# A change to a kernel

A Trainium2 kernel in raw Bass. Each change is traced through the code before it is run; then its result is given, and at the end why.

## The inputs

The reference program's inputs, by name, type and shape:

~~~text
x: float32 [12500, 256]
src: int32 [200000]
dst: int32 [200000]
edge_weight: float32 [200000]
L0_gnn_W: float32 [2, 4, 256, 32]
L0_gnn_b: float32 [2, 4, 32]
L0_gnn_att: float32 [1, 4, 64]
L0_gnn_scale: float32 [2, 4, 32]
L0_gnn_offset: float32 [2, 4, 32]
L1_gnn_W_msg: float32 [512, 256]
L1_gnn_b_msg: float32 [256]
L1_gnn_W_upd: float32 [512, 256]
L1_gnn_b_upd: float32 [256]
L1_gnn_gamma: float32 [256]
L1_gnn_beta: float32 [256]
~~~

## The kernel

This version passes the check below. Parts that the changes do not touch are left out, as marked.

~~~python
import concourse.bass as bass
from concourse import mybir
from contextlib import ExitStack
f32 = mybir.dt.float32
i32 = mybir.dt.int32
bf16 = mybir.dt.bfloat16
ALU = mybir.AluOpType
ACT = mybir.ActivationFunctionType
AX = mybir.AxisListType
N = 12500
E = 200000
NT = 98
NP = 49
# ... lines 14 to 16 left out
CROWS = 1664
NS = 1664
NGT = NS // 4
NG = 407
NC = 13
NB = 100
LANES = 125
COLS = 16
CAP = 48
PW = 5 * CAP + 2
# ... lines 27 to 49 stand in the diff
U_EDGE = {"u0": 12, "u1": 12}
U_ROOT = 2 + 16
# ... lines 52 to 55 left out
FIRSTS = [(2, c0, min(c0 + 4, NC)) for c0 in range(0, NC, 4)]
TABS = [(kind, c0, min(c0 + 4, NC)) for kind in range(2) for c0 in range(0, NC, 4)]
# ... lines 58 to 120 left out
def gnn(nc, x, xT, src, dst, srcB, dstB, ewB, dst0, W0, b0, att, scale, offset, Wm, bm, Wu, bu, gam, bet, cst, out):
    ctx = ExitStack()
    with ctx:
        def sb(name, shape, dt=f32):
            return ctx.enter_context(nc.sbuf_tensor(name, shape, dt))
        sems = {}
        def S(name):
            name = SHARED[name][0] if name in SHARED else name
            if name not in sems:
                sems[name] = ctx.enter_context(nc.semaphore("q_" + name))
            return sems[name]
        def base(name):
            return SHARED[name][1] if name in SHARED else 0
        def waitn(e, name, v):
            if not isinstance(v, int) or v > 0:
                e.wait_ge(S(name), v + base(name))
        def dram(name, shape, dt=f32):
            return nc.dram_tensor(name, shape, dt).ap()
        srcT = dram("d_src", (CROWS, 128), i32)
        dstT = dram("d_dst", (CROWS, 128), i32)
# ... lines 141 to 143 left out
        rows_l = d_l.rearrange("(a b) -> a b", b=256)
# ... lines 145 to 152 left out
        d_loc = dram("d_loc", (NS, 128))
        srcF, dstF = (t.rearrange("a b -> (a b)").rearrange("(a b c) -> a b c", b=128, c=1) for t in (srcT, dstT))
        big = sb("big", [128, NT + 1, 256])
# ... lines 156 to 165 left out
        zer = sb("zer", [128, 256])
        flg = sb("flg", [128, 1], i32)
        ident = c[:, C_ID:C_ID + 128]
        iota = c[:, C_IO:C_IO + 128]
        ltri = c[:, C_LT:C_LT + 128]
        ones = sb("ones", [128, 128])
        onesb = sb("onesb", [3, 128], bf16)
        b3 = sb("b3", [3, 3, 256], bf16)
# ... lines 174 to 177 left out
        A = sb("arena", [128, AW])
        small = sb("small", [128, 4, 112])
        wm = sb("wm", [128, 2, 512])
        wut = sb("wut", [128, 2, 256])
        bbt = sb("bbt", [128, 256])
        def carve(buf, start=0):
            at = [start]
            def take(*shape):
                n = 1
                for s in shape:
                    n *= s
                v = buf[:, at[0]:at[0] + n]
                at[0] += n
                assert at[0] <= buf.shape[1], at[0]
                if len(shape) == 1:
                    return v
                names = "abcd"[:len(shape)]
                return v.rearrange(f"p ({' '.join(names)}) -> p {' '.join(names)}",
                                   **{k: s for k, s in zip(names, shape)})
            return take
        PS = [ctx.enter_context(nc.psum_tensor(f"ps{i}", [128, 512], f32)) for i in range(8)]
        s_const, s_w, s_pad, s_tab, s_dl = (S(n) for n in ("const", "w", "pad", "tab", "dl"))
        s_A = S("A")
        s_Ap, s_At, s_tl = (S(n) for n in ("Ap", "At", "tl"))
# ... lines 202 to 208 left out
        def b16(v):
            return v.bitcast(bf16)
# ... lines 211 to 226 stand in the diff
        flat = big[:, :, :].rearrange("p a b -> p (a b)")
        take = carve(flat, 8000 + 3456 + 2 * NC * 128)
        tfp = grid(b16(take(1600)), 2)
        payp = b16(take(8000)).rearrange("p (c a t) -> p c a t", a=5, t=2)
# ... lines 231 to 235 left out
        take = carve(flat)
        OHS = [b16(take((NT * COLS + 32) // 2)) for _ in range(4)]
        LB = [b16(take(NT // 2)) for _ in range(2)]
        PR = [grid(b16(take(NT * COLS // 2)), NT) for _ in range(2)]
        EQ = [grid(b16(take(120)), COLS - 1) for _ in range(2)]
        RK = grid(b16(take(COLS)), 2)
# ... lines 242 to 247 stand in the diff
            return v.rearrange("p c (n t) -> p c n t", t=2)
        take = carve(A)
        padi = take(128).bitcast(i32)
        cnt = take(100)
        before = take(100)
        diag = take(100)
        thr, first, rows, part, lower, flag, wide = (take(1) for _ in range(7))
        ri = take(1).bitcast(i32)
        st, fi, la, nf, bA, bB, dC = (take(100) for _ in range(7))
        st_i, fi_i, la_i, le_i = (take(100).bitcast(i32) for _ in range(4))
        tS, cS, tfl = (take(NC) for _ in range(3))
        cI, tI = (take(NC).bitcast(i32) for _ in range(2))
        dbi = take(100).bitcast(i32)
        dbase = take(100)
        lim, tl, cm, ncnt, nrow, ovA, ovE, ovF, over = (take(1) for _ in range(9))
        offi = [take(1).bitcast(i32) for _ in range(4)]
        nci = take(1).bitcast(i32)
        nri = take(1).bitcast(i32)
        dg, nsr, fsl = (take(100) for _ in range(3))
        tSe, cSe, tfe = (take(NC) for _ in range(3))
# ... lines 268 to 274 stand in the diff
        TS = [take(2, 256) for _ in range(4)]
        UN = take(2, 128)
        srB = take(1600).bitcast(i32)
        dsB = take(1600).bitcast(i32)
        wB = take(1600)
        take = carve(A, 7680)
        gR = take(NC, 256)
        take = carve(A, 7680)
        edge = take(NC, 128)
        past = b16(take(NC * 64))
        take = carve(A, 11008)
# ... lines 286 to 288 left out
        take = carve(A)
# ... lines 290 to 307 left out
        take = carve(A)
# ... lines 309 to 311 left out
        take = carve(tabE[:, :, :, :].rearrange("p a b c -> p (a b c)"))
# ... lines 313 to 324 left out
        take = carve(big[:, :, :].rearrange("p a b -> p (a b)"))
# ... lines 326 to 355 left out
        block = ctx.enter_context(nc.Block())
# ... lines 357 to 359 left out
        def stored_p(e):
            e.wait_ge(S("b_s3"), 16 * NP)
        def stored_b(e):
            stored_own(e)
            stored_p(e)
            e.wait_ge(S("b_s1"), 16 * NP)
            e.wait_ge(S("b_s4"), 16 * NP)
# ... lines 367 to 369 left out
        def unsorted(e, name, body):
            r = e.alloc_register(name)
            e.load([r], flg[0:1, 0:1])
            with e.If_ne(r, 0):
# ... lines 374 to 414 stand in the diff
                    e.dma_start(buf[g % 4][:, :, 0:128 + LASTR],
                                xT.rearrange("(k p) n -> p k n", p=128)[:, :, j * 256:N]).then_inc(S(f"{p}_xt{g % 4}"), 16)
                else:
                    e.dma_start(buf[g % 4], xT.rearrange("(k p) n -> p k n", p=128)[:, :, bass.ds(j * 256, 256)])\
# ... lines 419 to 431 stand in the diff
                if q >= 0:
                    waitn(e, "a_gm", q + 1)
                    e.dma_start(pair(d_t, q), TS[q % 4]).then_inc(S(f"a_ts{q % 4}"), 16)
            drive(e, NP + 3, 4, load, tail=5)
            e.wait_ge(S("tb"), T_TILE)
            e.wait_ge(s_tl, 32)
            e.dma_start(d_tile.rearrange("c p -> p c"), tIe, allow_slow_non_contiguous=True).then_inc(s_tl, 16)
# ... lines 439 to 506 left out
        def _(e):
            e.memset(zer[:, :], 0.0).then_inc(s_pad, 1)
            e.memset(padi, -1).then_inc(s_pad, 1)
            e.memset(ones[:, :], 1.0).then_inc(s_pad, 1)
            e.wait_ge(s_A, A_ROW)
            e.indirect_dma_start(out=row_i[0:NT + 1, :], out_offset=None, in_=dst.rearrange("(p c) -> p c", p=125),
                                 in_offset=bass.IndirectOffsetOnAxis(ap=ri[0:NT + 1, :], axis=0)).then_inc(S("Ar"), 16)
            e.wait_ge(s_tab, 16 * 8)
            e.wait_ge(s_A, A_CHUNK)
            for k, (t, d) in enumerate(((dstF, gD.bitcast(i32)), (srcF, gS.bitcast(i32)))):
# ... lines 517 to 524 stand in the diff
                if not done(j, NB, 3):
                    waitn(e, "s_of", j - 2)
# ... lines 527 to 531 left out
            e.wait_ge(S("s_sc"), 16 * NB)
# ... lines 533 to 535 left out
            for cc in range(NC):
                e.indirect_dma_start(out=gR[:, cc, :], out_offset=None, in_=rows_l,
                                     in_offset=bass.IndirectOffsetOnAxis(ap=cIe[:, cc:cc + 1], axis=0)).then_inc(S(f"tg{cc // 4}"), 16)
# ... lines 539 to 548 left out
            waitn(e, "d_x", NP)
# ... lines 550 to 556 left out
            def slow():
                e.dma_start(uS[0:LANES, :], srcB).then_inc(S("u_l"), 16)
                e.dma_start(uD[0:LANES, :], dstB).then_inc(S("u_l"), 16)
# ... lines 560 to 598 left out
                e.dma_start(WU, Wu.rearrange("(k p) n -> p k n", p=128)).then_inc(S("u_w"), 16)
                e.dma_start(BB, bet.rearrange("(a n) -> a n", a=1).to_broadcast([128, 256])).then_inc(S("u_w"), 16)
# ... lines 601 to 612 left out
                looped(e, NT, final, tail=1)
                e.wait_ge(S("u_o"), 16 * NT)
# ... lines 615 to 624 stand in the diff
                    e.activation(tabS[:, c0 * 32:c1 * 32, :], v, ACT.Copy).then_inc(s_At, 1)
                else:
                    e.activation(tabK[:, c0 * 32:c1 * 32, :], v, ACT.Copy).then_inc(s_At, 1)
            def sort(j, g, i, a):
                h = g % 2
                if not done(j, NB):
                    waitn(e, "s_L", j + 1)
                    waitn(e, "s_pr", j - 1)
                    e.activation(LB[h][0:LANES, :], PS[h][0:LANES, 0:NT], ACT.Copy).then_inc(S("s_lb"), 1)
                    waitn(e, "s_F", j - 1)
                    e.activation(EQ[h][0:LANES], grid(PS[h][0:LANES, 256:496], COLS - 1), ACT.Square).then_inc(S("s_e2"), 1)
                    waitn(e, "s_e2", j + 1)
                    e.activation(EQ[h][0:LANES], EQ[h][0:LANES], ACT.Relu, scale=-1.0, bias=1.0).then_inc(S("s_eq"), 1)
                q = j - 2
                if 0 <= q < NP:
                    waitn(e, "a_re", q + 1)
                    waitn(e, "a_lk", q + 1)
                    for b in range(2):
                        for d in range(4):
                            v = e.activation(TS[q % 4][:, b, 128 + 32 * d:160 + 32 * d], TS[q % 4][:, b, 32 * d:32 * d + 32], ACT.Copy,
                                             scale=sm(q, 16 + 4 * b + d, 1))
                    v.then_inc(S("a_gm"), 1)
                if a:
                    waitn(e, f"a_ts{g}", 16 * uses(i, g, 4, 4))
                    waitn(e, "a_mm", j + 1)
                    e.activation(TS[g % 4][:, :, 0:128], q2(PS[6 + h][:, 0:256]), ACT.Relu).then_inc(S("a_re"), 1)
                if not done(j, NB, 2):
                    waitn(e, "s_run", q)
                    waitn(e, "s_of", q)
                    e.activation(over[0:NT, :], ends[0:NT, q:q + 1], ACT.Relu, scale=-1.0, bias=lim[0:NT, :]).then_inc(S("s_ov"), 1)
                    waitn(e, "s_ov", q + 1)
                    waitn(e, "s_sc", 16 * (q - 3))
                    e.activation(offi[q % 4][0:NT, :], over[0:NT, :], ACT.Identity, scale=-1.0, bias=lim[0:NT, :]).then_inc(S("s_of"), 1)
                    rec = REC[q % 4][0:NT].rearrange("p (r k) -> p r k", k=2)
                    waitn(e, "s_O", q + 1)
# ... lines 660 to 670 stand in the diff
                v = PS[n % 2][:, 0:(c1 - c0) * 128]
                if kind == 0:
                    e.activation(tabD[:, c0 * 32:c1 * 32, :], v.rearrange("p (a b) -> p a b", b=4), ACT.Copy).then_inc(S("ta"), 1)
                else:
                    e.activation(tabE[:, c0 * 32:c1 * 32, 1, :], v.rearrange("p (a b) -> p a b", b=4), ACT.Copy).then_inc(S("ta"), 1)
            e.wait_ge(S("tb"), T_DONE)
            e.activation(iotaP, iota, ACT.Copy).then_inc(S("e_io"), 1)
# ... lines 678 to 684 left out
            def own(j, o):
                if o == 1:
                    waitn(e, "d_mm", j + 1)
                    e.activation(FS(j), FS(j), ACT.Relu).then_inc(S("d_re"), 1)
# ... lines 689 to 695 left out
            def node(p, o):
# ... lines 697 to 706 left out
                if o == 12:
# ... lines 708 to 710 left out
                    for b in range(2):
                        e.activation(XN[:, b, :], X1[p % 2][:, b, :], ACT.Identity,
                                     bias=sb2(p, 104 + b, 1), scale=sb2(p, 102 + b, 1)).then_inc(S("b_nm"), 1)
# ... lines 714 to 744 left out
            def node1(p, o):
                u = UH[p % 3]
                if o == 1:
                    waitn(e, "g_mm", p)
                    waitn(e, "g_tr", p + 1)
                    for b in range(2):
                        a = e.activation(AT[:, 2 * b:2 * b + 2, :], q4(PG[:, :])[:, 2 * b:2 * b + 2, :], ACT.Copy,
                                         scale=has[:, 2 * p + b:2 * p + b + 1])
                    a.then_inc(S("g_at"), 1)
                if o == 4:
                    waitn(e, "g_h", p + 1)
                    e.activation(u, u, ACT.Relu).then_inc(S("g_re"), 1)
# ... lines 757 to 759 left out
                if o == 9:
                    waitn(e, "g_a1", 2 * (p + 1))
                    waitn(e, "g_rn", p + 1)
                    for b in range(2):
                        e.activation(u[:, b, :], u[:, b, :], ACT.Identity,
                                     bias=sm(p, 104 + b, 1), scale=sm(p, 102 + b, 1)).then_inc(S("g_n1"), 1)
# ... lines 766 to 768 left out
                if o == 16:
                    waitn(e, "g_rm", p + 1)
                    for b in range(2):
                        e.activation(u[:, b, :], u[:, b, :], ACT.Identity,
                                     bias=sm(p, 54 + b, 1), scale=sm(p, 52 + b, 1)).then_inc(S("g_n2"), 1)
            for g in range(F_END):
# ... lines 775 to 778 left out
                if g < NG:
                    waitn(e, "f_m", 2 * (g + 1))
                    e.activation(G1[g % 8], G1[g % 8], ACT.Relu).then_inc(S("f_re"), 1)
        @block.tensor
        def _(e):
            e.wait_ge(s_pad, 3)
            e.wait_ge(s_A, A_M)
# ... lines 786 to 802 stand in the diff
            def half(o, t, b, c0, n):
                for k in range(2):
# ... lines 805 to 811 stand in the diff
                    waitn(e, "s_lb", j - 1)
                    t = tfp[0:LANES, j * COLS:j * COLS + COLS, 0]
                    b15 = [LANES, COLS, COLS - 1]
# ... lines 815 to 835 left out
                if a:
                    waitn(e, "a_re", j - 1)
# ... lines 838 to 841 left out
                if not done(j, NB, 2):
                    waitn(e, "s_rec", j - 3)
                    waitn(e, "s_pay", j - 1)
                    for k in range(COLS):
                        for f, n, o in ((0, 2 + 2 * CAP, 0), (2 + 2 * CAP, 2 * CAP, 2), (2 + 4 * CAP, CAP, 2 + CAP)):
# ... lines 847 to 853 stand in the diff
            for cc in range(NC):
                m = e.matmul(PS[6][:, 2 + 2 * cc:4 + 2 * cc], past[0:NT - 1, cc * 128:(cc + 1) * 128], bet2[0:NT - 1, :], start=True, stop=True)
            m.then_inc(S("tp"), 1)
            for n, (kind, c0, c1) in enumerate(TABE):
                if kind == 0:
                    e.wait_ge(S(f"tg{c0 // 4}"), 16 * (c1 - c0))
                wait(e, S("ta"), n - 1)
                for cc in range(c0, c1):
                    m = e.transpose(PS[n % 2][:, (cc - c0) * 128:(cc - c0 + 1) * 128],
# ... lines 863 to 869 stand in the diff
                if o == 0:
                    waitn(e, "d_x", j - 1)
# ... lines 872 to 913 left out
            waitn(e, "b_pq", 3 * NP)
# ... lines 915 to 937 left out
            def node1(p, o):
                if o == 0:
                    waitn(e, "g_h", p)
                    waitn(e, "f_acc", min(LAST_ROW[p], 4 * NG))
                    for b in range(2):
                        for k in range(2):
                            m = e.transpose(PG[:, (2 * b + k) * 128:(2 * b + k + 1) * 128], big[:, 2 * p + b, k * 128:(k + 1) * 128], ident)
                    m.then_inc(S("g_tr"), 1)
# ... lines 946 to 952 stand in the diff
                    m.then_inc(S("g_mm"), 1)
            for g in range(F_END):
# ... lines 955 to 957 left out
            def slow():
# ... lines 959 to 969 left out
                def middle(j, g, i):
# ... lines 971 to 977 left out
                    bias(PS[3][:, 0:256], 1).then_inc(S("ump"), 1)
# ... lines 979 to 981 left out
                def final(j, g, i):
# ... lines 983 to 991 left out
                    bias(PS[5][:, 0:256], 2).then_inc(S("ufp"), 1)
# ... lines 993 to 995 left out
        def _(e):
            n = [0]
            def A1(ins):
# ... lines 999 to 1020 stand in the diff
            P1(e.tensor_copy(iotaB, iota))
            b15 = [128, COLS, COLS - 1]
            P1(e.tensor_tensor(msk, iota[:, 0:COLS - 1].unsqueeze(1).to_broadcast(b15),
                               iota[:, 0:COLS].unsqueeze(2).to_broadcast(b15), ALU.is_ge))
            P1(e.tensor_scalar(msk, msk, 1000.0, None, ALU.mult))
# ... lines 1026 to 1063 stand in the diff
                               accum_out=part[0:NT + 1, :]))
            A1(e.scalar_tensor_tensor(lower[0:NT + 1, :], rows[0:NT + 1, :], 1600.0, part[0:NT + 1, :], ALU.mult, ALU.add))
# ... lines 1066 to 1073 stand in the diff
            A1(e.tensor_scalar(bB[:, 0:NT], dC[:, 0:NT], 127.0, None, ALU.add))
            A1(e.tensor_copy(la_i[:, 0:NT], bB[:, 0:NT]))
            A1(e.tensor_scalar(le_i[:, 0:NT], la_i[:, 0:NT], 7, None, ALU.arith_shift_right))
# ... lines 1077 to 1104 left out
            A1(e.tensor_scalar(fsl[:, 0:NT], c[:, C_IO:C_IO + NT], -16.5, -27.5, ALU.mult, ALU.add))
            A1(e.tensor_tensor(fsl[:, 0:NT], fsl[:, 0:NT], a[:, 0:NT], ALU.add))
            A1(e.tensor_tensor(fsl[:, 0:NT], fsl[:, 0:NT], la[:, 0:NT], ALU.add))
# ... lines 1108 to 1120 stand in the diff
                P1(e.memset(OHS[g][:, NT * COLS:], 0.0))
            assert m[0] == S_PREP
            def sort(j, g, i, a):
# ... lines 1124 to 1129 stand in the diff
                    with nc.allow_low_precision("counts below 256"):
                        e.tensor_reduce(RK[L], grid(PS[2 + h][L, 0:7 * COLS], 7).unsqueeze(2).to_broadcast([LANES, COLS, 2, 7]),
                                        AX.X, ALU.add)\
                         .then_inc(S("s_rk"), 1)
                if not done(j, NB):
                    waitn(e, "s_O", j - 3)
                    b49 = [LANES, COLS, NT // 2, 2]
                    e.tensor_tensor(twos(ohs(OHS[g][L])), iotaB[L, 0:NT].rearrange("p (n t) -> p n t", t=2).unsqueeze(1).to_broadcast(b49),
                                    tfp[L, bass.ds(j * COLS, COLS), :].unsqueeze(2).to_broadcast(b49), ALU.is_equal).then_inc(S("s_oh"), 1)
                if 0 <= q < NP:
                    waitn(e, "a_ar", q)
                    waitn(e, "a_re", q + 1)
# ... lines 1142 to 1149 left out
                if not done(j, NB, 1):
                    waitn(e, "s_F", j - 2)
                    waitn(e, "s_lb", j)
                    e.tensor_tensor(PR[1 - h][L], ohs(OHS[(g - 1) % 4][L]),
                                    LB[1 - h][L, :].unsqueeze(1).to_broadcast([LANES, COLS, NT]), ALU.mult).then_inc(S("s_pr"), 1)
                if 0 <= q < NP:
                    waitn(e, "a_u", q + 1)
                    e.tensor_reduce(bh(sm(q, 0, 8)), h4(UN), AX.X, ALU.add).then_inc(S("a_ar"), 1)
                if not done(j, NB, 2):
# ... lines 1159 to 1161 left out
                    e.tensor_tensor(PAY[h][L, :, 2:PW].rearrange("p c (a n t) -> p c a n t", a=5, t=2),
                                    twos(OHR[L]).unsqueeze(2).to_broadcast(b5),
                                    payp[L, bass.ds((j - 2) * COLS, COLS)].unsqueeze(3).to_broadcast(b5), ALU.mult).then_inc(S("s_pay"), 1)
# ... lines 1165 to 1170 left out
            def T1(ins):
                m[0] += 1
                ins.then_inc(S("tb"), 1)
                e.wait_ge(S("tb"), m[0])
            B = slice(0, NT)
            e.wait_ge(S("s_run"), NB)
# ... lines 1177 to 1185 left out
            e.wait_ge(S("tp"), 1)
# ... lines 1187 to 1189 left out
            e.wait_ge(S("tp"), 2)
# ... lines 1191 to 1197 left out
            T1(e.tensor_reduce(cm[B], made[B], AX.X, ALU.max))
            T1(e.tensor_tensor(ovA[B], run[B], lim[B], ALU.is_gt))
            T1(e.scalar_tensor_tensor(ovs[B, 1:2], cm[B], float(CAP), ovA[B], ALU.is_gt, ALU.add))
# ... lines 1201 to 1211 stand in the diff
                w = sli[:, 0:(c1 - c0) * 128].rearrange("p (a b) -> p a b", b=4)
                T1(e.tensor_scalar(w, v, 14, None, ALU.arith_shift_right))
                T1(e.tensor_scalar(v, v, 16383, None, ALU.bitwise_and))
# ... lines 1215 to 1222 stand in the diff
            e.wait_ge(S("e_io"), 1)
            regs = [e.alloc_register(f"dvt{k}") for k in range(4)]
            def edge0(j, g, i):
# ... lines 1226 to 1230 left out
                if not done(j, NG):
                    e.tensor_tensor(OH[g % 2], iotaP.unsqueeze(1).to_broadcast(b4),
                                    tabE[:, j, 0, :].unsqueeze(2).to_broadcast(b4), ALU.is_equal).then_inc(S("e_oh"), 1)
# ... lines 1234 to 1239 left out
            def own(j, o):
                if o == 2:
# ... lines 1242 to 1244 left out
                    e.tensor_reduce(bh(so(j, 32, 8)), h4(FS(j)), AX.X, ALU.add).then_inc(S("d_hs"), 1)
                    waitn(e, "d_u", j + 1)
                    e.tensor_reduce(bh(so(j, 0, 8)), h4(US), AX.X, ALU.add).then_inc(S("d_ar"), 1)
# ... lines 1248 to 1373 left out
            def node1(p, o):
# ... lines 1375 to 1391 left out
                if o in (8, 15):
# ... lines 1393 to 1395 left out
                    waitn(e, names[1], p + 1)
                    e.scalar_tensor_tensor(sm(p, rn, 2), sm(p, at, 4).rearrange("p (b t) -> p b t", t=2)[:, :, 0], -1.0,
# ... lines 1398 to 1404 stand in the diff
                    e.wait_ge(S("g_x"), 16 * (p + 1))
                    waitn(e, "g_gm", p + 1)
# ... lines 1407 to 1422 left out
            def slow():
# ... lines 1424 to 1440 left out
                def norm(U, buf, to, n, eps):
# ... lines 1442 to 1445 left out
                    def wide(v):
# ... lines 1447 to 1537 left out
def constants():
# ... lines 1539 to 1542 left out
    c[:, C_IO:C_IO + 128] = p[None, :]
    c[:, C_LT:C_LT + 128] = p[None, :] < p[:, None]
# ... lines 1545 to 1550 stand in the diff
    import concourse.bacc as _bacc
    from concourse import mybir as _mybir
# ... lines 1553 to 1570 left out
~~~

## The check

Each version is built for the chip and then run in the instruction-level simulator with its race detector on. The run must end, and the outputs must be finite and agree with the reference within bounds. A version can fail by a data race, a semaphore race, a deadlock, NaN or inf, wrong values, a read of memory that it has not written, or a refusal by the build. The simulator fills memory that was never written with NaN and refuses most reads of bytes that still belong to an earlier tile.

## Change 1, to the kernel above

~~~diff
--- before.py
+++ after.py
@@ -27,23 +27,24 @@
 LROWS = 19
 LC = LROWS * 128
 ZROW = NT * LROWS
-C_ID, C_IO, C_LT, C_PID, C_STEP, C_DUMP = 0, 128, 256, 384, 385, 398
-CW = 399
+C_ID, C_IO, C_LT, C_PID, C_STEP, C_DUMP, C_BIG = 0, 128, 256, 384, 385, 398, 399
+CW = 400
 AW = 12032
 A_M = 3
 A_ROW = A_M + 2
-A_BIAS = A_ROW + 3 + 2 + 15 + 1
-A_CNT = A_BIAS + 4
+A_CNT = A_ROW + 2 + 5 + 4
 A_FLAG = A_CNT + 2
 A_TILE = A_FLAG + 8 + 14 + 2 + 4 + 1
 A_CHUNK = A_TILE + 4
-A_LOC = A_CHUNK + 10
-S_PREP = 9 + 13 + 6 + 2
+A_BIAS = A_CHUNK + 9 + 2 * 5 + 1
+A_LOC = A_BIAS + 1
+P_TILE, P_NODE, P_W1, P_DST, P_W2 = 10, 11, 12, 14, 16
+S_PREP = P_W2 + 2 + 6
 T_ENDS = 5
 T_STEP = T_ENDS + 4
 T_CHUNK = T_STEP + 2
 T_TILE = T_CHUNK + 1
-T_FLAG = T_TILE + 7
+T_FLAG = T_TILE + 7 + 5
 T_FIRST = T_FLAG + 4
 T_DONE = T_FIRST + 12 + 1
 U_KEYS = {"u0": 4, "u1": 3}
@@ -211,16 +212,16 @@
         def grid(v, n):
             return v.rearrange("p (a b) -> p a b", b=n)
         take = carve(big[:, :, :].rearrange("p a b -> p (a b)"))
-        dst_i = take(1600).bitcast(i32)
-        nxt_i = take(1600).bitcast(i32)
-        row_i = take(1600).bitcast(i32)
-        junk = take(1600)
-        junk2 = take(1600)
         brow = take(3, 256)
         bpart = take(3, 256)
         brem = take(3, 256)
         bsum = take(3, 256)
         bbf = take(3, 128).bitcast(bf16)
+        row_i = take(1600).bitcast(i32)
+        junk = take(1600)
+        junk2 = take(1600)
+        tileA = take(1600).bitcast(i32)
+        dst_i = take(1600).bitcast(i32)
         gS = take(NC, 128)
         gD = take(NC, 128)
         g13, h13 = (v[:, 0:NC * NT].rearrange("p (a b) -> p a b", a=NC) for v in (junk, junk2))
@@ -242,6 +243,9 @@
         OHR = grid(b16(take(CAP * COLS // 2)), CAP)
         PAY = [grid(b16(take(COLS * PW // 2)), PW) for _ in range(2)]
         REC = [take(2 * CAP) for _ in range(4)]
+        take(9856 - 9762)
+        take(1600)
+        vt = take(1600)
         def ohs(v):
             return v[:, 0:NT * COLS].rearrange("p (c n) -> p c n", n=NT)
         def twos(v):
@@ -268,7 +272,8 @@
         cIe, tIe = (take(NC).bitcast(i32) for _ in range(2))
         ends = take(NB + 1)
         made = take(NB)
-        acol, dcol, ovs = take(1), take(2), take(2)
+        acol, nxt_i, ovs = take(1), take(1).bitcast(i32), take(2)
+        take(1)
         top = 128 + 100 * 19 + 8 + 9 + 6 + NC * 10 + 2 * NB + 6
         take = carve(A, top)
         XT0 = [take(2, 256) for _ in range(4)]
@@ -374,41 +379,31 @@
                 body()
         @block.sync
         def _(e):
+            e.dma_start(c[:, :], cst).then_inc(s_const, 16)
             e.dma_start(dst_i[0:125, :], dst.rearrange("(p c) -> p c", p=125)).then_inc(s_dl, 16)
-            e.dma_start(nxt_i[0:124, :], dst[1:1 + 124 * 1600].rearrange("(p c) -> p c", p=124)).then_inc(s_dl, 16)
-            e.dma_start(nxt_i[124:125, 0:1599], dst[1 + 124 * 1600:E].rearrange("(a c) -> a c", a=1)).then_inc(s_dl, 16)
-            e.dma_start(nxt_i[124:125, 1599:1600], dst[E - 1:E].rearrange("(a c) -> a c", a=1)).then_inc(s_dl, 16)
-            e.dma_start(c[:, :], cst).then_inc(s_const, 16)
             e.dma_start(srB[0:LANES, :], srcB).then_inc(S("s_in"), 16)
-            e.dma_start(dsB[0:LANES, :], dstB).then_inc(S("s_in"), 16)
-            e.dma_start(wB[0:LANES, :], ewB).then_inc(S("s_in"), 16)
-            e.dma_start(dbi, dst0.rearrange("(a b) -> a b", a=1).to_broadcast([128, 100])).then_inc(S("s_in"), 16)
-            for t, s in ((srcT, src), (dstT, dst)):
+            for n, b in enumerate((b0.rearrange("(a o) h d -> a (o h d)", a=1), bm.rearrange("(a n) -> a n", a=1),
+                                   bu.rearrange("(a n) -> a n", a=1))):
+                e.dma_start(brow[0:3, n, :], b.to_broadcast([3, 256])).then_inc(S("s_br"), 16)
+            e.dma_start(wB[0:LANES, :], ewB).then_inc(S("s_inw"), 16)
+            for t, s in ((dstT, dst), (srcT, src)):
                 e.dma_start(t[0:1562, :], s[0:1562 * 128].rearrange("(a b) -> a b", b=128)).then_inc(s_tab, 16)
                 e.dma_start(t[1562:1563, 0:64], s[1562 * 128:E].rearrange("(a b) -> a b", a=1)).then_inc(s_tab, 16)
             e.wait_ge(s_pad, 3)
-            for t, q in ((srcT, zer[:, 0:128].bitcast(i32)), (dstT, padi)):
+            for t, q in ((dstT, padi), (srcT, zer[:, 0:128].bitcast(i32))):
                 e.dma_start(t[1562:1563, 64:128], q[0:1, 0:64]).then_inc(s_tab, 16)
                 e.dma_start(t[1563:1664, :], q[0:101, :]).then_inc(s_tab, 16)
-            e.dma_start(rows_l[0:14 * 128, :].rearrange("(b p) c -> p b c", p=128),
-                        zer[:, :].unsqueeze(1).to_broadcast([128, 14, 256])).then_inc(S("s_lz"), 16)
-            e.dma_start(rows_l[14 * 128:ZROW + 1, :], zer[0:ZROW + 1 - 14 * 128, :]).then_inc(S("s_lz"), 16)
-            for n, b in enumerate((b0.rearrange("(a o) h d -> a (o h d)", a=1), bm.rearrange("(a n) -> a n", a=1),
-                                   bu.rearrange("(a n) -> a n", a=1))):
-                e.dma_start(brow[0:3, n, :], b.to_broadcast([3, 256])).then_inc(s_w, 16)
+            e.dma_start(dsB[0:LANES, :], dstB).then_inc(S("s_ind"), 16)
+            e.dma_start(dbi, dst0.rearrange("(a b) -> a b", a=1).to_broadcast([128, 100])).then_inc(S("s_ind"), 16)
             for k in range(2):
                 for o in range(2):
                     e.dma_start(w0[:, k, o * 128:(o + 1) * 128].rearrange("p (h d) -> p h d", h=4),
                                 W0[o, :, k * 128:(k + 1) * 128, :].rearrange("h p d -> p h d")).then_inc(s_w, 16)
-            e.dma_start(wm[:, :, 0:256], Wm[0:256, :].rearrange("(k p) n -> p k n", p=128)).then_inc(s_w, 16)
-            e.dma_start(wm[:, :, 256:512], Wm[256:512, :].rearrange("(k p) n -> p k n", p=128)).then_inc(s_w, 16)
             for o in range(2):
                 e.dma_start(attb[:, o * 128:(o + 1) * 128].rearrange("p (h d) -> p h d", h=4),
                             att[0:1, :, o * 32:(o + 1) * 32].to_broadcast([128, 4, 32])).then_inc(s_w, 16)
             e.dma_start(scb[:, :], scale.rearrange("(a o) h d -> a (o h d)", a=1).to_broadcast([128, 256])).then_inc(s_w, 16)
             e.dma_start(ofb[:, :], offset.rearrange("(a o) h d -> a (o h d)", a=1).to_broadcast([128, 256])).then_inc(s_w, 16)
-            e.dma_start(wut[:, :, :], Wu[0:256, :].rearrange("(k p) n -> p k n", p=128)).then_inc(S("w2"), 16)
-            e.dma_start(bbt[:, :], bet.rearrange("(a n) -> a n", a=1).to_broadcast([128, 256])).then_inc(S("w2"), 16)
             def loadt(p, buf, j, g):
                 waitn(e, p + "_mm", j - 3)
                 if known(j, lambda j: j == NP - 1):
@@ -419,13 +414,24 @@
                      .then_inc(S(f"{p}_xt{g % 4}"), 16)
             loadt("a", XT0, 0, 0)
             loadt("a", XT0, 1, 1)
+            e.dma_start(rows_l[0:14 * 128, :].rearrange("(b p) c -> p b c", p=128),
+                        zer[:, :].unsqueeze(1).to_broadcast([128, 14, 256])).then_inc(S("s_lz"), 16)
+            e.dma_start(rows_l[14 * 128:ZROW + 1, :], zer[0:ZROW + 1 - 14 * 128, :]).then_inc(S("s_lz"), 16)
             e.wait_ge(s_A, A_TILE)
             e.dma_start(d_tile.rearrange("c p -> p c"), tI, allow_slow_non_contiguous=True).then_inc(s_tl, 16)
             e.wait_ge(s_tl, 16)
             e.dma_start(trow[:, :], d_tile).then_inc(s_tl, 16)
-            e.wait_ge(s_A, A_LOC)
-            e.dma_start(d_loc.rearrange("(c p) n -> p c n", p=128), gD).then_inc(S("lc"), 16)
+            e.dma_start(wm[:, :, 0:256], Wm[0:256, :].rearrange("(k p) n -> p k n", p=128)).then_inc(s_w, 16)
+            e.dma_start(wm[:, :, 256:512], Wm[256:512, :].rearrange("(k p) n -> p k n", p=128)).then_inc(s_w, 16)
+            e.dma_start(wut[:, :, :], Wu[0:256, :].rearrange("(k p) n -> p k n", p=128)).then_inc(S("w2"), 16)
+            e.dma_start(bbt[:, :], bet.rearrange("(a n) -> a n", a=1).to_broadcast([128, 256])).then_inc(S("w2"), 16)
+            e.dma_start(nxt_i[0:124, :], dst[1600:E].rearrange("(p c) -> p c", c=1600)[:, 0:1],
+                        allow_slow_non_contiguous=True).then_inc(s_dl, 16)
+            e.dma_start(nxt_i[124:125, :], dst[E - 1:E].rearrange("(a c) -> a c", a=1)).then_inc(s_dl, 16)
             def load(j, g, i):
+                if j == 8:
+                    e.wait_ge(s_A, A_LOC)
+                    e.dma_start(d_loc.rearrange("(c p) n -> p c n", p=128), gD).then_inc(S("lc"), 16)
                 if j + 2 < NP:
                     loadt("a", XT0, j + 2, g + 2)
                 q = j - 3
@@ -517,8 +523,6 @@
                 for cc in range(NC):
                     e.indirect_dma_start(out=d[:, cc, :], out_offset=None, in_=t,
                                          in_offset=bass.IndirectOffsetOnAxis(ap=cI[:, cc:cc + 1], axis=1)).then_inc(S(f"Ag{k}"), 16)
-            e.wait_ge(s_w, 16 * 13)
-            e.wait_ge(S("s_prep"), S_PREP)
             e.wait_ge(S("s_lz"), 32)
             def sort(j, g, i, a):
                 h = g % 2
@@ -615,10 +619,24 @@
             unsorted(e, "pool_u", slow)
         @block.scalar
         def _(e):
-            e.wait_ge(s_pad, 3)
-            for n, (kind, c0, c1) in enumerate(TABS + FIRSTS):
+            def doubled(v):
+                return v.unsqueeze(2).to_broadcast([LANES, NB * COLS, 2])
+            e.wait_ge(S("s_inw"), 16)
+            e.activation(payp[0:LANES, :, 1], doubled(wB[0:LANES]), ACT.Copy).then_inc(S("s_pc"), 1)
+            e.wait_ge(S("s_prep"), P_TILE)
+            e.activation(tfp[0:LANES], doubled(tileA[0:LANES]), ACT.Copy).then_inc(S("s_pc"), 1)
+            e.wait_ge(S("s_prep"), P_NODE)
+            e.activation(payp[0:LANES, :, 0], doubled(srB[0:LANES]), ACT.Relu, scale=16384.0, bias=c[0:LANES, C_BIG:C_BIG + 1]).then_inc(S("s_pc"), 1)
+            e.wait_ge(S("s_prep"), P_W1)
+            e.activation(payp[0:LANES, :, 3], doubled(wB[0:LANES]), ACT.Copy).then_inc(S("s_pc"), 1)
+            e.wait_ge(S("s_prep"), P_DST)
+            e.activation(payp[0:LANES, :, 2], doubled(dsB[0:LANES].bitcast(f32)), ACT.Copy).then_inc(S("s_pc"), 1)
+            e.wait_ge(S("s_prep"), P_W2)
+            e.activation(payp[0:LANES, :, 4], doubled(wB[0:LANES]), ACT.Copy).then_inc(S("s_pc"), 1)
+            def block(n):
+                kind, c0, c1 = (TABS + FIRSTS)[n]
                 e.wait_ge(s_Ap, n + 3)
-                v = PS[n % 2][:, 0:(c1 - c0) * 128].rearrange("p (a b) -> p a b", b=4)
+                v = PS[6 + n % 2][:, 0:(c1 - c0) * 128].rearrange("p (a b) -> p a b", b=4)
                 if kind == 0:
                     e.activation(tabN[:, c0 * 32:c1 * 32, :], v, ACT.Copy, scale=-1.0).then_inc(s_At, 1)
                 elif kind == 1:
@@ -660,11 +678,14 @@
                     e.activation(ends[0:NT, q + 1:q + 2], PS[4 + h][0:NT, 0:1], ACT.Identity, bias=ends[0:NT, q:q + 1]).then_inc(S("s_run"), 1)
                     e.activation(rec[:, :, 0], PS[4 + h][0:NT, 2:2 + CAP], ACT.Identity, bias=dbase[0:NT, q:q + 1])
                     e.activation(rec[:, :, 1], PS[4 + h][0:NT, 2 + CAP:2 + 2 * CAP], ACT.Copy).then_inc(S("s_rec"), 1)
+                if 0 <= j - 53 < len(TABS + FIRSTS):
+                    block(j - 53)
             sorting(e, sort)
             e.wait_ge(S("s_sc"), 16 * NB)
             e.wait_ge(S("s_run"), NB)
             e.wait_ge(S("lc"), 16)
-            for t0 in range(0, 55, 11):
+            e.wait_ge(s_Ap, 2 + len(TABS + FIRSTS))
+            for t0 in (0, 11, 22, 55, 66):
                 e.activation(big[:, t0:t0 + 11, :], zer[:, :].unsqueeze(1).to_broadcast([128, 11, 256]), ACT.Copy).then_inc(S("e_z"), 1)
             for n, (kind, c0, c1) in enumerate(TABE):
                 e.wait_ge(S("tp"), n + 3)
@@ -786,17 +807,17 @@
             e.matmul(PS[6][0:NT + 1, 0:1], before[0:125, 0:NT + 1], ones[0:125, 0:1], start=True, stop=True).then_inc(s_Ap, 1)
             e.wait_ge(s_const, 16)
             e.wait_ge(s_A, A_CNT)
-            e.matmul(PS[7][:, 0:NT + 1], ones[0:NT + 1, :], diag[0:NT + 1, 0:NT + 1], start=True, stop=True)
-            e.matmul(PS[7][:, NT + 1:NT + 2], ones[0:125, :], flag[0:125, :], start=True, stop=True).then_inc(s_Ap, 1)
-            for n, (kind, c0, c1) in enumerate(TABS + FIRSTS):
-                if c0 == 0 and kind < 2:
-                    e.wait_ge(s_A, (A_LOC, A_LOC + 1)[kind])
+            e.matmul(PS[7][:, 0:NT + 1], ones[0:NT + 1, :], diag[0:NT + 1, 0:NT + 1], start=True, stop=True).then_inc(s_Ap, 1)
+            def block(n):
+                kind, c0, c1 = (TABS + FIRSTS)[n]
+                e.wait_ge(s_A, A_LOC + 1)
+                waitn(e, "a_re", NP)
                 wait(e, s_At, n - 1)
                 for cc in range(c0, c1):
                     v = (gD, gS)[kind][:, cc, :] if kind < 2 else nf[:, cc:cc + 1].to_broadcast([128, 128])
-                    m = e.transpose(PS[n % 2][:, (cc - c0) * 128:(cc - c0 + 1) * 128], v, ident)
+                    m = e.transpose(PS[6 + n % 2][:, (cc - c0) * 128:(cc - c0 + 1) * 128], v, ident)
                 m.then_inc(s_Ap, 1)
-            e.wait_ge(s_w, 16 * 13)
+            e.wait_ge(s_w, 16 * 8)
             e.wait_ge(s_A, A_BIAS)
             def bias(o, n):
                 return e.matmul(o, onesb[0:3, :], b3[0:3, n, :], start=False, stop=True)
@@ -805,7 +826,6 @@
                     e.matmul(o, t[:, k, b * 128:(b + 1) * 128], w0[:, k, c0:c0 + 128], start=(k == 0), stop=False)
                 return e.matmul(o, onesb[0:3, :], b3[0:3, 0, c0:c0 + 128], start=False, stop=True)
             e.wait_ge(S("s_prep"), S_PREP)
-            e.wait_ge(s_At, len(TABS + FIRSTS))
             def sort(j, g, i, a):
                 h = g % 2
                 if not done(j, NB):
@@ -847,7 +867,11 @@
                             m = e.matmul(PS[4 + h][:, o:o + n], OHS[(g - 2) % 4][0:LANES, k * NT:k * NT + 128],
                                          PAY[h][0:LANES, k, f:f + n], start=(k == f == 0), stop=(k == COLS - 1 and n == CAP))
                     m.then_inc(S("s_O"), 1)
+                if 0 <= j - 52 < len(TABS + FIRSTS):
+                    block(j - 52)
             sorting(e, sort)
+            e.wait_ge(s_At, len(TABS + FIRSTS))
+            e.wait_ge(s_w, 16 * 10)
             e.wait_ge(S("tb"), T_ENDS)
             e.matmul(PS[6][0:NT, 0:1], upto[0:NT, 0:NT], ones[0:NT, 0:1], start=True, stop=True).then_inc(S("tp"), 1)
             e.wait_ge(S("tb"), T_STEP)
@@ -863,7 +887,8 @@
                                     gR[:, cc, :].rearrange("p (r k) -> p k r", k=2)[:, kind, :], ident)
                 m.then_inc(S("tp"), 1)
             e.wait_ge(S("tb"), T_FLAG)
-            e.matmul(PS[6][:, 32:33], ones[0:NT, :], ovs[0:NT, 0:1], start=True, stop=True).then_inc(S("tp"), 1)
+            e.matmul(PS[6][:, 32:33], ones[0:NT, :], ovs[0:NT, 0:1], start=True, stop=False)
+            e.matmul(PS[6][:, 32:33], ones[0:125, :], flag[0:125, :], start=False, stop=True).then_inc(S("tp"), 1)
             e.wait_ge(S("tb"), T_DONE)
             e.wait_ge(S("w2"), 32)
             def own(j, o):
@@ -946,7 +971,7 @@
                 if o == 2:
                     waitn(e, "g_at", p + 1)
                     if p == 0:
-                        e.wait_ge(s_w, 16 * 15)
+                        e.wait_ge(s_w, 16 * 12)
                     for b in range(2):
                         for k in range(2):
                             m = e.matmul(PG[:, b * 256:(b + 1) * 256], AT[:, 2 * b + k, :], WUB[:, k, :], start=(k == 0), stop=(k == 1))
@@ -999,22 +1024,14 @@
                 n[0] += 1
                 ins.then_inc(s_A, 1)
                 e.wait_ge(s_A, n[0])
-            e.wait_ge(s_const, 16)
-            A1(e.tensor_scalar(thr, c[:, C_PID:C_PID + 1], 128.0, None, ALU.mult))
-            e.wait_ge(s_dl, 64)
-            A1(e.tensor_copy(first[0:125, :], dst_i[0:125, 0:1]))
-            A1(e.tensor_scalar(before[0:125, :], c[0:125, C_IO:C_IO + 100], 128.0, first[0:125, :], ALU.mult, ALU.is_gt))
-            assert n[0] == A_M
-            e.wait_ge(s_Ap, 1)
-            A1(e.tensor_scalar(rows[0:NT + 1, :], PS[6][0:NT + 1, 0:1], -1.0, 0.0, ALU.add, ALU.max))
-            A1(e.tensor_copy(ri[0:NT + 1, :], rows[0:NT + 1, :]))
-            assert n[0] == A_ROW
             m = [0]
             def P1(ins):
                 m[0] += 1
                 ins.then_inc(S("s_prep"), 1)
                 e.wait_ge(S("s_prep"), m[0])
             L = slice(0, LANES)
+            e.wait_ge(s_const, 16)
+            A1(e.tensor_scalar(thr, c[:, C_PID:C_PID + 1], 128.0, None, ALU.mult))
             P1(e.tensor_copy(ltb, ltri))
             P1(e.tensor_copy(idb, ident))
             P1(e.tensor_scalar(ngb, ident, -1.0, None, ALU.mult))
@@ -1026,38 +1043,29 @@
             P1(e.tensor_scalar(tl, c[:, C_PID:C_PID + 1], float(LC), None, ALU.mult))
             P1(e.tensor_copy(ends[:, 0:1], tl))
             P1(e.tensor_scalar(lim, tl, float(LC - CAP), None, ALU.add))
-            e.wait_ge(S("s_in"), 64)
-            P1(e.tensor_scalar(junk[L].bitcast(i32), srB[L], 7, None, ALU.arith_shift_right))
-            b2t = [LANES, NB * COLS, 2]
-            def doubled(v):
-                return v.unsqueeze(2).to_broadcast(b2t)
-            P1(e.tensor_copy(tfp[L], doubled(junk[L].bitcast(i32))))
-            P1(e.tensor_scalar(junk[L].bitcast(i32), srB[L], 127, None, ALU.bitwise_and))
-            P1(e.tensor_scalar(payp[L, :, 0], doubled(junk[L].bitcast(i32)), 1.0, 16384.0, ALU.add, ALU.mult))
-            P1(e.tensor_copy(dbase, dbi))
-            b100 = [LANES, NB, COLS]
-            P1(e.tensor_tensor(grid(junk2[L], COLS), grid(dsB[L], COLS), dbase[L].unsqueeze(2).to_broadcast(b100), ALU.subtract))
-            P1(e.tensor_copy(payp[L, :, 2], doubled(junk2[L])))
-            P1(e.tensor_scalar(junk[L], junk2[L], 255.0, 0.0, ALU.is_gt, ALU.add, accum_out=wide[L]))
-            P1(e.tensor_copy(payp[L, :, 1], doubled(wB[L])))
-            P1(e.tensor_tensor(junk[L], wB[L], payp[L, :, 1, 0], ALU.subtract))
-            P1(e.tensor_copy(payp[L, :, 3], doubled(junk[L])))
-            P1(e.tensor_tensor(junk2[L], junk[L], payp[L, :, 3, 0], ALU.subtract))
-            P1(e.tensor_copy(payp[L, :, 4], doubled(junk2[L])))
-            A1(e.tensor_tensor(junk[0:125, :], dst_i[0:125, :], nxt_i[0:125, :], ALU.is_gt))
-            A1(e.tensor_reduce(flag[0:125, :], junk[0:125, :], AX.X, ALU.add))
-            A1(e.tensor_tensor(flag[0:125, :], flag[0:125, :], wide[0:125, :], ALU.add))
-            e.wait_ge(s_w, 16 * 13)
-            A1(e.memset(onesb[:, :], 1.0))
-            A1(e.memset(bsum[0:3], 0.0))
-            for k in range(3):
+            e.wait_ge(s_dl, 16)
+            A1(e.tensor_copy(first[0:125, :], dst_i[0:125, 0:1]))
+            A1(e.tensor_scalar(before[0:125, :], c[0:125, C_IO:C_IO + 100], 128.0, first[0:125, :], ALU.mult, ALU.is_gt))
+            assert n[0] == A_M
+            e.wait_ge(s_Ap, 1)
+            A1(e.tensor_scalar(rows[0:NT + 1, :], PS[6][0:NT + 1, 0:1], -1.0, 0.0, ALU.add, ALU.max))
+            A1(e.tensor_copy(ri[0:NT + 1, :], rows[0:NT + 1, :]))
+            assert n[0] == A_ROW
+            e.wait_ge(S("s_in"), 16)
+            P1(e.tensor_scalar(tileA[L], srB[L], 7, None, ALU.arith_shift_right))
+            assert m[0] == P_TILE
+            P1(e.tensor_scalar(srB[L], srB[L], 127, None, ALU.bitwise_and))
+            assert m[0] == P_NODE
+            def split(k):
                 A1(e.tensor_copy(bbf[0:3], brow[0:3]))
                 A1(e.tensor_copy(bpart[0:3], bbf[0:3]))
                 A1(e.tensor_tensor(brow[0:3], brow[0:3], bpart[0:3], ALU.subtract))
                 A1(e.tensor_scalar(brem[0:3], bpart[0:3], c[0:3, C_ID + k:C_ID + k + 1], None, ALU.mult))
                 A1(e.tensor_tensor(bsum[0:3], bsum[0:3], brem[0:3], ALU.add))
-            A1(e.tensor_copy(b3[:, :, :], bsum[0:3]))
-            assert n[0] == A_BIAS
+            A1(e.memset(onesb[:, :], 1.0))
+            A1(e.memset(bsum[0:3], 0.0))
+            e.wait_ge(S("s_br"), 48)
+            split(0)
             e.wait_ge(S("Ar"), 16)
             A1(e.tensor_copy(junk2[0:NT + 1, :], row_i[0:NT + 1, :]))
             A1(e.tensor_scalar(junk[0:NT + 1, :], junk2[0:NT + 1, :], thr[0:NT + 1, :], 0.0, ALU.is_lt, ALU.add,
@@ -1066,8 +1074,8 @@
             A1(e.tensor_scalar(diag[0:NT + 1, :], c[0:NT + 1, C_ID:C_ID + 100], lower[0:NT + 1, :], None, ALU.mult))
             assert n[0] == A_CNT
             e.wait_ge(s_Ap, 2)
-            A1(e.tensor_copy(st, PS[7][:, 0:100]))
-            A1(e.tensor_copy(st_i, st))
+            A1(e.tensor_copy(st[:, 0:NT + 1], PS[7][:, 0:NT + 1]))
+            A1(e.tensor_copy(st_i[:, 0:NT + 1], st[:, 0:NT + 1]))
             assert n[0] == A_FLAG
             A1(e.tensor_tensor(dC[:, 0:NT], st[:, 1:NT + 1], st[:, 0:NT], ALU.subtract))
             A1(e.tensor_scalar(has[:, :], dC[:, 0:NT], 0.0, None, ALU.is_gt))
@@ -1108,13 +1116,32 @@
             A1(e.tensor_reduce(ovF, fsl[:, 0:NT], AX.X, ALU.max))
             A1(e.tensor_scalar(ovF, ovF, 0.0, None, ALU.is_gt))
             A1(e.tensor_scalar(tfl, tS, 128.0, None, ALU.mult))
+            e.wait_ge(S("s_pc"), 1)
+            P1(e.tensor_tensor(wB[L], wB[L], payp[L, :, 1, 0], ALU.subtract))
+            assert m[0] == P_W1
+            e.wait_ge(S("s_ind"), 32)
+            P1(e.tensor_copy(dbase, dbi))
+            b100 = [LANES, NB, COLS]
+            P1(e.tensor_tensor(grid(dsB[L].bitcast(f32), COLS), grid(dsB[L], COLS), dbase[L].unsqueeze(2).to_broadcast(b100), ALU.subtract))
+            assert m[0] == P_DST
+            P1(e.tensor_scalar(junk[L], dsB[L].bitcast(f32), 255.0, 0.0, ALU.is_gt, ALU.add, accum_out=wide[L]))
+            split(1)
+            e.wait_ge(S("s_pc"), 4)
+            P1(e.tensor_tensor(wB[L], wB[L], payp[L, :, 3, 0], ALU.subtract))
+            assert m[0] == P_W2
+            split(2)
+            A1(e.tensor_copy(b3[:, :, :], bsum[0:3]))
+            assert n[0] == A_BIAS
             P1(e.tensor_scalar(tSe, c[:, C_STEP:C_STEP + NC], c[:, C_PID:C_PID + 1], None, ALU.subtract))
+            e.wait_ge(S("s_pc"), 5)
             P1(e.tensor_tensor(edge, iota.unsqueeze(1).to_broadcast([128, NC, 128]), tSe.unsqueeze(2).to_broadcast([128, NC, 128]), ALU.add))
-            e.wait_ge(S("Ag0"), 16 * NC)
-            A1(e.tensor_tensor(gD, gD.bitcast(i32), tfl.unsqueeze(2).to_broadcast([128, NC, 128]), ALU.subtract))
-            assert n[0] == A_LOC
-            e.wait_ge(S("Ag1"), 16 * NC)
-            A1(e.tensor_copy(gS, gS.bitcast(i32)))
+            def edges_in():
+                e.wait_ge(S("Ag0"), 16 * NC)
+                A1(e.tensor_tensor(gD, gD.bitcast(i32), tfl.unsqueeze(2).to_broadcast([128, NC, 128]), ALU.subtract))
+                assert n[0] == A_LOC
+                e.wait_ge(S("Ag1"), 16 * NC)
+                A1(e.tensor_copy(gS, gS.bitcast(i32)))
+            e.wait_ge(S("s_pc"), 6)
             for h in range(2):
                 P1(e.memset(PAY[h][:, :, 0:2], 1.0))
             for g in range(4):
@@ -1124,6 +1151,8 @@
                 h = g % 2
                 q = j - 1
                 f = TS[q % 4][:, :, 0:128]
+                if j == 5:
+                    edges_in()
                 if not done(j, NB, 2):
                     waitn(e, "s_or", j - 2)
                     waitn(e, "s_F", j - 1)
@@ -1201,11 +1230,17 @@
             T1(e.scalar_tensor_tensor(ovE[B], c[B, C_PID:C_PID + 1], -16.5, acol[B], ALU.mult, ALU.add))
             T1(e.tensor_scalar(ovE[B], ovE[B], 27.5, None, ALU.is_gt))
             T1(e.tensor_tensor(ovs[B, 0:1], ovE[B], ovs[B, 1:2], ALU.add))
+            e.wait_ge(S("lc"), 16)
+            e.wait_ge(s_dl, 48)
+            e.wait_ge(s_Ap, 2 + len(TABS + FIRSTS))
+            D = slice(0, 125)
+            T1(e.tensor_tensor(vt[D, 0:1599], dst_i[D, 0:1599], dst_i[D, 1:1600], ALU.is_gt))
+            T1(e.tensor_reduce(part[D, :], vt[D, 0:1599], AX.X, ALU.add))
+            T1(e.tensor_tensor(flag[D, :], dst_i[D, 1599:1600], nxt_i[D, :], ALU.is_gt))
+            T1(e.tensor_tensor(flag[D, :], flag[D, :], part[D, :], ALU.add))
+            T1(e.tensor_tensor(flag[D, :], flag[D, :], wide[D, :], ALU.add))
             assert m[0] == T_FLAG
             e.wait_ge(S("s_sc"), 16 * NB)
-            e.wait_ge(S("lc"), 16)
-            for t0 in range(55, NT + 1, 11):
-                e.tensor_copy(big[:, t0:t0 + 11, :], zer[:, :].unsqueeze(1).to_broadcast([128, 11, 256])).then_inc(S("e_z"), 1)
             for n, (c0, c1) in enumerate(PARTS):
                 e.wait_ge(S("ta"), 2 * n + 1 if c1 < NC else len(TABE))
                 v = tabD[:, c0 * 32:c1 * 32, :]
@@ -1215,8 +1250,10 @@
                 T1(e.tensor_scalar(v, v, float(NROW - 1), None, ALU.min))
                 T1(e.tensor_scalar(tabE[:, c0 * 32:c1 * 32, 0, :], w, -1.0, None, ALU.add))
                 assert n or m[0] == T_FIRST
+                t0 = (33, 44, 77, 88)[n]
+                e.tensor_copy(big[:, t0:t0 + 11, :], zer[:, :].unsqueeze(1).to_broadcast([128, 11, 256])).then_inc(S("e_z"), 1)
             e.wait_ge(S("tp"), 3 + len(TABE))
-            T1(e.scalar_tensor_tensor(flg[:, :], PS[6][:, 32:33], st[:, NT + 1:NT + 2], ovF, ALU.add, ALU.add))
+            T1(e.tensor_tensor(flg[:, :], PS[6][:, 32:33], ovF, ALU.add))
             assert m[0] == T_DONE
             e.wait_ge(s_tl, 64)
             e.wait_ge(S("e_z"), 9)
@@ -1398,7 +1435,7 @@
                                            sm(p, rc, 2), ALU.mult, ALU.mult).then_inc(S(names[2]), 1)
                 if o == 10:
                     if p == 0:
-                        e.wait_ge(s_w, 16 * 15)
+                        e.wait_ge(s_w, 16 * 12)
                     waitn(e, "g_n1", 2 * (p + 1))
                     e.tensor_tensor(u, u, bc2(GM), ALU.mult).then_inc(S("g_gm"), 1)
                 if o == 11:
@@ -1545,6 +1582,7 @@
     c[:, C_PID] = p
     c[:, C_STEP:C_STEP + NC] = p[:, None] + 128 * np.arange(NC, dtype=np.float32)[None, :]
     c[:, C_DUMP] = NROW + p
+    c[:, C_BIG] = 16384
     return c
 def kernel(**inputs):
     import numpy as _np
~~~

### Trace

1. The diff, hunk by hunk.
   - Constants: `C_BIG`, the A_ and P_ counts, `T_FLAG` +5.
   - Carve of `big`: `dst_i` moves to 9856, `tileA` is new, and `vt` is carved over `gS`.
   - Arena: `nxt_i` becomes one column.
   - Sync: DMAs reordered; `s_in` split into `s_in`, `s_inw`, `s_ind`; `s_br` new; `wm` moved after `A_TILE`; `d_loc` moved into `load` at j 8.
   - Pool: two waits removed.
   - Scalar: six `s_pc` conversions; `block` runs inside the sort on PS[6], PS[7]; zeroing rows change.
   - Tensor: `block` at j 52 to 63; `s_w` waits 8, 10, 12; the flag matmul moves.
   - Vector: reordered preparation, `edges_in` at j 5, the order check in the T phase.
   - `constants()`: `c[:, C_BIG] = 16384`.

2. Do the counts agree?
   - P1: ltb, idb, ngb, iotaB, two msk, tl, ends, lim make 9; tileA 10, AND 11, wB 12, dbase 13, dsB 14, wide 15, wB 16. Then tSe, edge, two PAY and four OHS make 24 = `P_W2 + 2 + 6`.
   - A1: 3, then 5, then two memsets, split(0) and four more make 16 = `A_CNT`.
   - After `A_CHUNK`: nine, two splits, b3, which matches `A_BIAS`; gD makes `A_LOC`.
   - T: five added. `s_Ap`: 2 + 12 = 14, as `block` expects.

3. Does the carve of `big` collide?
   - brow to bbf end at 3456, row_i 5056, junk 6656, junk2 8256, tileA 9856, dst_i 11456, gS 13120, gD 14784. tfp starts at 8000 + 3456 + 3328 = 14784.
   - In the sort carve REC ends at 9762, the pad reaches 9856, 1600 skips `dst_i`, and `vt` is 11456 to 13056, inside gS.
   - tileA lies under PAY and REC. Vector waits `s_pc` 6 before the PAY memsets, and ScalarE is strict FIFO, so tileA's reader has finished.
   - OHS covers brow and bsum; the b3 copy with its A1 wait precedes those memsets.
   - `vt` is written after `s_Ap` ≥ 14, so the gS transposes are done.

4. Are the in-place conversions ordered?
   - wB: scalar raises `s_pc` 1 after reading it, vector waits 1 and subtracts (P_W1), scalar makes plane 3 (`s_pc` 4), vector waits 4 and subtracts (P_W2), scalar makes plane 4.
   - dsB: scalar's plane 2 waits P_DST 14, and vector reaches 14 before it waits `s_pc` 4, so there is no cycle.
   - `edge` (7680 to 9344) covers parts of srB (6739 to 8339) and dsB (8339 to 9939). The wait for `s_pc` 5 covers both.
   - `Relu(16384*x + 16384)` is (x+1)*16384, which is never negative. `c` has landed, since P_NODE follows `s_const`.

5. Can the moved blocks collide or hang?
   - PE at j 52 waits `a_re` 49, which scalar gives at j 48, so PS[6] and PS[7] have been evacuated on the printed lines.
   - At j 54 block 2 waits `s_At` 1, given by scalar's block 0 at j 53, which waits `s_Ap` 3 from PE's j 52. Scalar's j 53 waits name `s_L` 54 and `s_O` 52, both from PE's step 53. No cycle appears.
   - Last: PE block 11 at j 63, scalar at j 64. The later PS[6] matmul follows the wait on `s_At` 12.
   - `j == 5` and `j == 8` need a Python integer; the driver is left out, but `REC[q % 4]` and `TS[q % 4]` already index lists by it.

6. Is `edges_in` late enough to stall anything? Pool issues both gathers before its sort, after `A_CHUNK`. Vector at j 5 waits for them; sync at j 8 waits `A_LOC`, having already issued loads through node 9. `lc` is awaited only after the sort. This path drains.

7. Zeroing. Scalar takes rows 0 to 33 and 55 to 77, vector 33 to 55 and 77 to 99, making 5 + 4 = 9 as the wait on `e_z` expects. `dst_i` lies in rows 38 to 44, zeroed by vector after its own flag work. gD's DMA and transposes are covered by `lc` and `s_Ap` 14.

8. The split DMA semaphores.
   - `s_inw` counts one DMA, `s_in` one, `s_ind` two, `s_br` three; each wait names the full total.
   - `s_dl`: the wait for 16 happens with one DMA issued, because the two `nxt_i` DMAs follow `s_A` ≥ `A_TILE`, itself after that wait. The wait for 48 is the total.
   - `nxt_i`: 198400 / 1600 = 124 rows plus one, filling 125 partitions.

9. `s_w` is treated differently. The first group is four `w0`, two `attb`, `scb` and `ofb`: eight DMAs, 128. Later sync issues `wm[:, :, 0:256]` and `wm[:, :, 256:512]`, also `.then_inc(s_w, 16)`, reaching 160. PE waits `e.wait_ge(s_w, 16 * 8)` before the sort. Can the two `wm` DMAs help to meet 128?

10. What lies between the groups on sync: `loadt` twice with no positive `a_mm` value, the `s_lz` DMAs, `s_A` ≥ `A_TILE`, and `s_tl` ≥ 16.
   - At this wait `s_tl` counts only the `d_tile` store.
   - `A_TILE` comes from vector, whose printed waits up to there are `s_const`, `s_dl`, `s_Ap`, `s_in`, `s_br`, `Ar`. The old `e.wait_ge(s_w, 16 * 13)` in vector was removed, as was pool's. PE's early `s_Ap` increments precede its `s_w` wait. Lines 1077 to 1104 are left out.
   - So no printed wait on `s_w` itself orders completion of the first eight before the issue of `wm`.
   - The Trainium skill's page on DMA says that completion is not FIFO per issuing engine, and that two DMAs in flight sharing one semaphore can let a wait pass before the earlier one has landed.
   - If both `wm` DMAs could complete (32) with only six of the first group complete (96), `s_w` would be 128 while `scb` and `ofb` are in flight. PE's wait would then be met by the wrong increments. Before the change, all thirteen increments were awaited together.

11. The later `s_w` waits, 160 after the sort and `16 * 12` at node 0, add two increments whose issue is left out; nothing is claimed of them. The flag matmul pair opens with start=True and closes with stop=True on one column, and vector reads it after `tp`.

12. Weighing. Memory, counts and progress close on printed lines. The likely fault is the partial wait on `s_w`: 128 out of a possible 160, with likely the last two DMAs unordered against the first eight. In time they will usually have landed, so values would probably be right, but the detector judges order. The forecast is a semaphore race on `s_w`. The remaining doubt is whether the detector treats one queue's DMAs as ordered.

Verdict before the run: it fails with a semaphore race (chance of passing: 36 in 100).

### Result

The version passed the check. It also gave the right result on a Trainium2 chip.

## Why change 1 passed

A near version failed with a data race:

~~~text
RaceCondition: Single-core race (core 0)
WRITE(arena) without proper synchronization with prior op READ(arena) which is Activation instruction #5, but this WRITE is only synchronized with Activation instructions through #4.
Prior Instruction I-13649 : ACT Activation wait:S[q_s_prep]>=14 out=[dt.bfloat16@big_set+32772:[[50688, 125], [10, 1600], [1, 2]]] in=[dt.float32@arena_set+8339:[[12032, 125], [1, 1600], [0, 2]], 0, 1, 0] func=ActivationFunctionType.Copy  update:S[q_s_pc]++1
[cut]
~~~

From that version to this one:

~~~diff
--- before.py
+++ after.py
@@ -1134,4 +1134,5 @@
             assert n[0] == A_BIAS
             P1(e.tensor_scalar(tSe, c[:, C_STEP:C_STEP + NC], c[:, C_PID:C_PID + 1], None, ALU.subtract))
+            e.wait_ge(S("s_pc"), 5)
             P1(e.tensor_tensor(edge, iota.unsqueeze(1).to_broadcast([128, NC, 128]), tSe.unsqueeze(2).to_broadcast([128, NC, 128]), ALU.add))
             def edges_in():
~~~

The tightest place is the reuse of the `dsB` bytes. The carve puts `dsB` at arena columns 8339 to 9939 and `edge` at 7680 to 9344, so writing `edge` overwrites 1005 columns that the scalar engine still reads in its fifth conversion, `doubled(dsB[0:LANES].bitcast(f32))`.

On the vector queue the nearest earlier wait on `s_pc` is `e.wait_ge(S("s_pc"), 4)`, needed for the second subtraction on `wB`. It covers conversions one to four, among them the third, which reads `srB`, but not the fifth. `e.wait_ge(S("s_pc"), 5)` just before the `edge` write closes that gap.

The near version lacks only this line. Its message names a write to the arena, a prior read by "Activation instruction #5" at `arena_set+8339`, and synchronization "through #4". The read is named outright; that the write is `edge` follows from the code, since it is the only arena write that vector issues between the missing wait and its wait for 6, and its range overlaps. The rule comes from the message: a write must be synchronized with the other engine's last read of the overlapping bytes, not an earlier one.

No cycle arises: the fifth conversion waits for `P_DST`, 14, which vector reaches before it waits for 4 or 5. The later `e.wait_ge(S("s_pc"), 6)` adds the sixth conversion, which fills plane 4 of `payp`, but comes after `edge`; the reader of `tileA`, the second conversion, is already covered by the wait for 4.

The trace in hindsight. Step 4 reached the real risk and closed it with the right line. Steps 9, 10 and 12 turned the verdict: "the last two DMAs unordered against the first eight". Step 12 assumed, with one doubt named, that the checker would report this partial wait on a shared DMA semaphore. No message shown supports that, and this run reported nothing.

The printed order does put the `wm` DMAs behind `e.wait_ge(s_A, A_TILE)` and the wait for the `d_tile` store, long after the eight were issued. That order, above all the wait for a later DMA of the same queue, speaks against an early count, and should have lowered the certainty.

The Trainium skill's DMA page says that a count can pass early when two DMAs in flight share one semaphore. The simulator's silence and one correct chip run do not remove that hazard for two DMAs in flight. Why the checker accepts the wait is not shown.

Step 10's example was also weak: it left `scb` and `ofb` in flight, while PE's printed matmuls after that wait read `w0`. The passing version still has this wait.

To carry over. When a buffer is reused after another engine's numbered conversions, match the wait to the last conversion that reads the overlapping bytes. Keep a hazard taken from a skill page apart from a prediction that the checker will report it.
